# A change to a kernel

A Trainium2 kernel in raw Bass. Each change is traced through the code before it is run; then its result is given, and at the end why.

## The inputs

The reference program's inputs, by name, type and shape:

~~~text
x: float32 [32, 128, 128]
cond_1024: float32 [32, 128]
L0_cond_Wx: float32 [128, 512]
L0_cond_Wh: float32 [128, 512]
L0_cond_b: float32 [512]
L0_ffn_norm_weight: float32 [128]
L0_ffn_router_w: float32 [8, 128]
L0_ffn_sw1: float32 [128, 512]
L0_ffn_sb1: float32 [512]
L0_ffn_sw2: float32 [512, 128]
L0_ffn_sb2: float32 [128]
L0_ffn_ew1: float32 [8, 128, 512]
L0_ffn_eb1: float32 [8, 512]
L0_ffn_ew2: float32 [8, 512, 128]
L0_ffn_eb2: float32 [8, 128]
~~~

## The kernel

This version passes the check below. Parts that the changes do not touch are left out, as marked.

~~~python
import concourse.bass as bass
from concourse import mybir
from contextlib import ExitStack
F32 = mybir.dt.float32
F32R = mybir.dt.float32r
I32 = mybir.dt.int32
BF16 = mybir.dt.bfloat16
F16 = mybir.dt.float16
ALU = mybir.AluOpType
ACT = mybir.ActivationFunctionType
AX = mybir.AxisListType
N = 32
T = 128
D = 128
HID = 512
E = 8
X = E + 1
KT = HID // 128
GATES = 4
GS = 128 // N
# ... lines 21 to 27 stand in the diff
ZB = 3
OPEN = LAG + 1
OPEN_WEIGHT = 1
WRING = 5
RING = 6
H_SCALE = 2.0 ** 12
WH_SCALE = 2.0 ** 14
WH_LEAST = 2.0 ** -40
EPS_RMS = 1e-8
EPS_TOP = 1e-6
ROW_B1 = 0
ROW_B2 = ROW_B1 + TILES
# ... lines 40 to 45 stand in the diff
class Segment:
    def __init__(self, ffn, lstm, base, start=LEAD, lead=LEAD, last=False, has_final=True):
# ... lines 48 to 59 stand in the diff
        for l in self.steps:
            if self.transposes_x(l):
                self.spare.append("x_next")
            if l == self.stats_at:
# ... lines 64 to 66 left out
            if l == start + 1 and ffn is not None:
                self.spare.append("comb")
            if l == start + 3 and has_final:
                self.spare.append("final")
    def tiles_at(self, l):
# ... lines 72 to 78 stand in the diff
    def held_back(self, l):
        return [j for j in self.first_layer(l)[-1:] if j < TILES - 1]
    def beside(self, l):
        return self.held_back(l - 1) + ([2] if self.ffn is not None and l == self.start else [])
    def taken_on(self, l):
        opened = range(3, OPEN) if self.ffn is not None and l == self.start else []
        return [*opened, *(j for j in self.first_layer(l) if j not in self.held_back(l))]
    def weighed_at(self, l):
        return [j // KT - 1 for j in self.tiles_at(l) if j >= KT and j % KT == 0]
# ... lines 88 to 107 stand in the diff
        def sb(name, shape, dt=F32):
            return ctx.enter_context(nc.sbuf_tensor(name, shape, dt))
# ... lines 110 to 113 left out
        x_chunk = sb("x_chunk", [128, GS, D])
        x_t = sb("x_t", [D, TOK])
        x_res = sb("x_res", [128, GS, D])
        out_sb = sb("out_sb", [128, GS, D])
# ... lines 118 to 130 left out
        hs = sb("hs", [128, (STEPS + LEAD) * N])
# ... lines 132 to 139 left out
        nw_scaled = sb("nw_scaled", [128, 1])
        rw_scaled = sb("rw_scaled", [128, E])
        ident, ones = sb("ident", [128, 128]), sb("ones", [128, 1])
        before = sb("before", [128, E, E])
        minus_half = sb("minus_half", [128, NG])
        stats = sb("stats", [128, NG, 1 + 3 * E])
        raw_logits = sb("raw_logits", [128, NG, E])
        var, rms = sb("var", [128, NG]), sb("rms", [128, NG])
        logits, probs = sb("logits", [128, NG, E]), sb("probs", [128, NG, E])
        above, equal = sb("above", [128, NG, E, E]), sb("equal", [128, NG, E, E])
# ... lines 150 to 158 stand in the diff
        w_hi = sb("w_hi", [128, X, 2, HID], F32R)
        w_lo = sb("w_lo", [128, X, 2, HID], F32R)
        h_full = [sb(f"h_full{s}", [128, TOK]) for s in range(RING)]
        h_hi = [sb(f"h_hi{s}", [128, TOK], F32R) for s in range(RING)]
        h_lo = [sb(f"h_lo{s}", [128, TOK], F32R) for s in range(RING)]
        weighted = [sb(f"weighted{s}", [128, TOK]) for s in range(2)]
        acc = sb("acc", [128, TOK])
        summed = sb("summed", [128, TOK])
        gate_ps = [ps(f"gate_ps{s}") for s in range(2)]
        z_ps = [ps(f"z_ps{s}") for s in range(ZB)]
        eo_ps = [ps(f"eo_ps{s}") for s in range(2)]
        spare_ps = ps("spare_ps")
# ... lines 171 to 174 left out
        s_w = [sem(f"w_dma{x_}") for x_ in range(X)]
        s_x = sem("x_chunk_dma")
        s_given_in = sem("given_dma")
        s_res = sem("x_res_dma")
        s_out = sem("out_dma")
# ... lines 180 to 184 left out
        s_bias = sem("bias_in_bank")
# ... lines 186 to 189 left out
        s_spare = sem("spare_written")
        s_spare_read = sem("spare_read")
# ... lines 192 to 201 left out
        s_w_hi = sem("w_hi_done")
        s_w_split = sem("w_split_done")
        s_z = sem("z_done")
        s_hf = sem("h_full_done")
        s_hi = sem("h_hi_done")
        s_lo = sem("h_lo_done")
        s_l2 = sem("h_used")
        s_wt = sem("weighted_done")
        s_acc = sem("acc_done")
        s_sq = sem("h_sq_done")
        s_copied = sem("lead_copied")
        s_raw = sem("raw_logits_done")
        s_var = sem("var_done")
        s_rms = sem("rms_done")
        s_logits = sem("logits_done")
        s_probs = sem("probs_done")
        s_route = sem("route_step")
        s_xhi = sem("xn_hi_done")
        s_xlo = sem("xn_lo_done")
        s_comb = sem("comb_done")
        s_total = sem("total_done")
        s_norm = sem("comb_step")
        s_masked = sem("ties_masked")
# ... lines 225 to 231 stand in the diff
        PARAM_STEPS = 7
        block = ctx.enter_context(nc.Block())
# ... lines 234 to 269 stand in the diff
            sp.dma_start(given[0:N, :], cond).then_inc(s_given_in, 16)
            sp.dma_start(given[N:, :], b.rearrange("(g p) -> g p", p=128)).then_inc(s_given_in, 16)
            load_x(0)
            for r, src in rows:
                sp.dma_start(params_in[r:r + src.shape[0], :], src).then_inc(s_params_in, 16)
            def load_expert(n):
                w1, w2 = (sw1, sw2) if n == 0 else (ew1[n - 1], ew2[n - 1])
                sp.dma_start(w_raw[n % WRING][:, 0, :], w1).then_inc(s_w[n], 16)
                sp.dma_start(w_raw[n % WRING][:, 1, :].rearrange("p (j o) -> p j o", j=KT),
                             w2.rearrange("(j p) o -> p j o", p=128)).then_inc(s_w[n], 16)
            for n in range(WRING):
                load_expert(n)
            def segment(g):
                if not g.tail and not g.last:
                    sp.wait_ge(s_spare, g.use("x_first") + 1 if g.first else g.base)
                    load_x(g.lstm + 1)
# ... lines 286 to 305 stand in the diff
            sp.wait_ge(s_spare_read, FINAL_USE + 1)
            store(CHUNKS - 1)
            sp.wait_ge(s_out, 16 * CHUNKS)
        @block.gpsimd
        def _(pool):
# ... lines 311 to 323 left out
            ordered(nc.gpsimd.affine_select(out=before[:, :, :], in_=before[:, :, :], compare_op=ALU.is_gt,
                                            fill=0.0, base=0, pattern=[[1, E], [-1, E]], channel_multiplier=0))
            nc.gpsimd.memset(minus_half[:, :], -0.5).then_inc(s_consts, 1)
            pool.wait_ge(s_consts, 3)
            def segment(g):
# ... lines 329 to 364 stand in the diff
            act.dma_start(wh_raw[:, :], Wh).then_inc(s_wh_in, 16)
# ... lines 366 to 378 stand in the diff
            nc.scalar.mul(wx[:, 0:S], wx_raw[:, 0:S], unit[:, UNIT_WX_HALF:UNIT_WX_HALF + 1])
            nc.scalar.mul(wx[:, S:], wx_raw[:, S:], unit[:, UNIT_WX:UNIT_WX + 1]).then_inc(s_wx, 1)
# ... lines 381 to 383 left out
            def squares(g, k):
                act.wait_ge(s_hs, g.step(GS * (k + 1)))
                if k == 0 and not g.first:
                    act.wait_ge(s_copied, g.lstm)
# ... lines 388 to 400 stand in the diff
                        s = g.step(l)
                        act.wait_ge(s_gates, s + 1)
# ... lines 403 to 410 stand in the diff
                        relu(g.ffn, j)
                    if g.opens(l) and not g.first:
                        relu(g.lstm, 0)
# ... lines 414 to 430 stand in the diff
            run(act, segment)
        @block.vector
        def _(dve):
# ... lines 434 to 443 left out
            nc.vector.tensor_reduce(row_max[:, :], wh_raw[:, :], AX.X, ALU.max, apply_absolute_value=True).then_inc(s_row_max, 1)
# ... lines 445 to 450 left out
            for column, factor in ((UNIT_WH, WH_SCALE), (UNIT_WH_HALF, WH_SCALE / 2), (UNIT_WX, WH_SCALE * H_SCALE),
                                   (UNIT_WX_HALF, WH_SCALE * H_SCALE / 2)):
                nc.vector.tensor_scalar(unit[:, column:column + 1], wh_top_inv[:, :], factor, None, ALU.mult).then_inc(s_unit, 1)
            nc.vector.tensor_scalar(unit[:, UNIT_TANH:UNIT_TANH + 1], wh_top[:, :], 1.0 / (WH_SCALE * H_SCALE), None, ALU.mult).then_inc(s_unit, 1)
# ... lines 455 to 457 left out
            nc.vector.tensor_scalar(b_cols[:, GATES - 1:], eo_ps[1][:, N + GATES - 1:N + GATES], unit[:, UNIT_WX:UNIT_WX + 1], None, ALU.mult).then_inc(s_bcols, 1)
# ... lines 459 to 462 left out
            nc.vector.tensor_scalar(h_init[:, :], eo_ps[1][:, 0:N], H_SCALE, None, ALU.mult).then_inc(s_given, 1)
            dve.wait_ge(s_wh, 1)
            wh_step(nc.vector.tensor_copy(wh_parts[:, 0, :], wh[:, :]))
            nc.vector.tensor_tensor(wh_parts[:, 1, :], wh[:, :], wh_parts[:, 0, :], ALU.subtract).then_inc(s_wh, 1)
            def prepare_params(l):
                if l == 1:
                    dve.wait_ge(s_spare, intro.use("params") + 1)
                    nc.vector.tensor_copy(params[:, :], spare_ps[:, 0:ROWS]).then_inc(s_spare_read, 1)
                    dve.wait_ge(s_spare_read, intro.use("params") + 1)
# ... lines 472 to 478 left out
                if l == 4:
                    param_step(nc.vector.tensor_tensor(rw_rest[:, 1, :], rw_rest[:, 0, :], rw_parts[:, 1, :], ALU.subtract))
# ... lines 481 to 542 stand in the diff
                        take_spare(g, l)
                    if g.has_step(l):
# ... lines 545 to 549 left out
                        nc.vector.scalar_tensor_tensor(uv[:, :, :], now[:, 0:2, :], 1.0, now[:, 3:5, :], ALU.add, ALU.mult).then_inc(s_uv, 1)
                        dve.wait_ge(s_uv, s + 1)
                        nc.vector.scalar_tensor_tensor(nxt[:, GATES, :], uv[:, 1, :], 0.5, uv[:, 0, :], ALU.mult, ALU.add).then_inc(s_c, 1)
                        nc.vector.tensor_scalar(o_scaled[:, :], now[:, 2, :], 1.0, H_SCALE / 2, ALU.add, ALU.mult).then_inc(s_o, 1)
# ... lines 554 to 562 left out
                    if g.has_step(l):
                        dve.wait_ge(s_tanh_c, s + 1)
                        dve.wait_ge(s_o, s + 1)
                        cols = slice(l * N, (l + 1) * N)
                        nc.vector.tensor_tensor(h_a[:, cols], o_scaled[:, :], tanh_c[:, :], ALU.mult).then_inc(s_ha, 1)
                        nc.vector.tensor_tensor(hs[:, cols], o_scaled[:, :], tanh_c[:, :], ALU.mult).then_inc(s_hs, 1)
                        dve.wait_ge(s_hs, s + 1)
                        nc.vector.tensor_tensor(h_b[:, cols], hs[:, cols], h_a[:, cols], ALU.subtract).then_inc(s_h, 1)
                    if g.first:
                        take_spare(g, l)
                    if l == g.start + 3 and g.has_final:
# ... lines 574 to 596 stand in the diff
                    for n in g.weighed_at(l):
                        weigh(g.ffn, n)
                    if g.opens(l):
                        for j in range(0 if g.first else 1, 2):
                            split(g.lstm, j)
# ... lines 602 to 608 stand in the diff
            def to_spare(g_use):
                wait(pe, s_spare_read, g_use)
# ... lines 611 to 624 stand in the diff
                bank = gate_ps[(l // GS) % 2]
                if g.first and l == 0:
                    pe.wait_ge(s_wh, 1)
                    pe.wait_ge(s_given, 1)
                    for k in range(GATES):
                        c0 = k * 128
                        last = nc.tensor.matmul(bank[:, c0:c0 + N], wh[:, k * D:(k + 1) * D], h_init[:, :], start=False, stop=False,
                                                skip_group_check=True)
                    last.then_inc(s_gates, 1)
# ... lines 634 to 637 left out
                cols = slice(prev * N, (prev + 1) * N)
                wait(pe, s_ha, s)
                for h, parts in ((h_a, (0, 1)), (h_b, (0,))):
                    for k in range(GATES):
                        c0 = k * 128 + (l % GS) * N
                        for w in parts:
                            if h is h_b and k == 0 and w == 0:
                                wait(pe, s_h, s)
                            last = nc.tensor.matmul(bank[:, c0:c0 + N], wh_parts[:, w, k * D:(k + 1) * D], h[:, cols], start=False,
# ... lines 647 to 684 stand in the diff
                    pe.wait_ge(s_consts, 1)
                    for bank in gate_ps:
                        last = nc.tensor.matmul(bank[:, :], opener[:, 0:128], opener[:, :], start=True, stop=True)
                    last.then_inc(s_opened, 1)
                    pe.wait_ge(s_consts, 2)
                    pe.wait_ge(s_row_max, 1)
                    nc.tensor.transpose(eo_ps[0][:, 0:128], row_max[:, 0:1].broadcast_to([128, 128]), ident[:, :]).then_inc(s_setup_ps, 1)
                    pe.wait_ge(s_given_in, 32)
                    nc.tensor.transpose(eo_ps[1][:, 0:N + GATES], given[:, :], ident[0:N + GATES, 0:N + GATES]).then_inc(s_setup_ps, 1)
                    transpose_x(0, g.use("x_first"))
# ... lines 695 to 701 stand in the diff
                    if g.first and l == 0:
                        pe.wait_ge(s_params_in, 6 * 16)
                        to_spare(g.use("params"))
                        nc.tensor.transpose(spare_ps[:, 0:ROWS], params_in[:, :], ident[0:ROWS, 0:ROWS]).then_inc(s_spare, 1)
# ... lines 706 to 716 stand in the diff
                        if OPEN <= j + LAG < TILES:
                            layer1(g.ffn, j + LAG)
                        layer2(g, j)
# ... lines 720 to 733 stand in the diff
                            nc.tensor.matmul(spare_ps[:, c0 + 1:c0 + 1 + 3 * E], h_a[:, cols], parts, start=True, stop=False)
                            last = nc.tensor.matmul(spare_ps[:, c0 + 1:c0 + 1 + 3 * E], h_b[:, cols], parts, start=False, stop=True)
                        last.then_inc(s_spare, 1)
# ... lines 737 to 743 stand in the diff
            run(pe, segment)
            final(CHUNKS - 1, FINAL_USE)
# ... lines 746 to 765 left out
~~~

## The check

Each version is built for the chip and then run in the instruction-level simulator with its race detector on. The run must end, and the outputs must be finite and agree with the reference within bounds. A version can fail by a data race, a semaphore race, a deadlock, NaN or inf, wrong values, a read of memory that it has not written, or a refusal by the build. The simulator fills memory that was never written with NaN and refuses most reads of bytes that still belong to an earlier tile.

## Change 1, to the kernel above

~~~diff
--- before.py
+++ after.py
@@ -21,7 +21,7 @@
 STEPS = 16
 TOK = STEPS * N
 NG = STEPS // GS
-CHUNKS = T // STEPS
+CHUNKS = T // STEPS + 1
 TILES = X * KT
 LEAD = 4
 LAG = 3
@@ -40,6 +40,16 @@
 ROW_NW = ROW_B2 + X
 ROW_RW = ROW_NW + 1
 ROWS = ROW_RW + E
+def steps_in(c):
+    return STEPS // 2 if isinstance(c, int) and c in (0, CHUNKS - 1) else STEPS
+def tokens(c):
+    return steps_in(c) * N
+def groups(c):
+    return steps_in(c) // GS
+def first_step(c):
+    return 0 if isinstance(c, int) and c == 0 else c * STEPS - STEPS // 2
+def first_group(c):
+    return 0 if isinstance(c, int) and c == 0 else c * NG - NG // 2
 def wait(eng, sem, value):
     if not isinstance(value, int) or value > 0:
         eng.wait_ge(sem, value)
@@ -48,12 +58,15 @@
         self.ffn, self.lstm, self.base = ffn, lstm, base
         self.first, self.last, self.tail = ffn is None, last, lstm is None
         self.has_final = has_final
-        self.start, self.end = start, STEPS + lead
-        self.before = STEPS + start
+        self.size = STEPS if lstm is None else steps_in(lstm)
+        self.start, self.end = start, self.size + lead
+        self.before = (steps_in(ffn) if ffn is not None else 0) + start
         self.steps = range(start, self.end)
-        self.stats_at, self.scale_at = (None, None) if self.tail else (STEPS, STEPS + 1)
+        self.stats_at, self.scale_at = (None, None) if self.tail else (self.size, self.size + 1)
         later = 0 if self.first else 1
-        self.take_stats_at, self.take_scale_at = (None, None) if self.tail else (STEPS + later, STEPS + 1 + later)
+        self.take_stats_at, self.take_scale_at = (None, None) if self.tail else (self.size + later, self.size + 1 + later)
+        self.copy_at = start + 1 if start < LEAD or self.size < STEPS else 2 * GS
+        self.squares_at = [STEPS - 6, STEPS - 4, STEPS - 2, STEPS] if self.size == STEPS else [self.size - 2, self.size]
         self.spare = []
         if self.first:
             self.spare += ["x_first", "params"]
@@ -72,7 +85,8 @@
         if self.ffn is None or l < self.start:
             return range(0)
         work = [j + sum(OPEN <= k + LAG < TILES for k in range(j)) for j in range(TILES)]
-        per_step = (2 * TILES - OPEN + OPEN_WEIGHT) / (self.end - self.start)
+        n = self.end - self.start
+        per_step = max((2 * TILES - OPEN + OPEN_WEIGHT) / n, (work[TILES - LAG - 1] + 1) / (n - 1))
         return [j for j in range(TILES) if int(work[j] / per_step) == l - self.start]
     def first_layer(self, l):
         return [j + LAG for j in self.tiles_at(l) if OPEN <= j + LAG < TILES]
@@ -88,20 +102,20 @@
     def opens(self, l):
         return not self.tail and l == self.end - 1
     def has_step(self, l):
-        return not self.tail and not (self.last and l >= STEPS)
+        return not self.tail and not (self.last and l >= self.size)
     def transposes_x(self, l):
-        return not self.tail and not self.last and l == STEPS - GS
+        return not self.tail and not self.last and l == self.size - GS
     def starts_gates(self, l):
-        return not self.tail and l % GS == 1 and not (self.last and l // GS + 1 >= NG)
+        return not self.tail and l % GS == 1 and not (self.last and l // GS + 1 >= self.size // GS)
     def primes(self, l):
         k = l // GS + 1
-        if self.tail or (self.last and k >= NG) or l % GS not in (2, 3):
+        if self.tail or (self.last and k >= self.size // GS) or l % GS not in (2, 3):
             return None
         return k, range(0, 2) if l % GS == 2 else range(2, GATES)
     def use(self, name):
         return self.base + self.spare.index(name)
     def step(self, l):
-        return self.lstm * STEPS + l
+        return first_step(self.lstm) + l
 def adaln_ffn_kernel(nc, x, cond, Wx, Wh, b, nw, rw, sw1, sb1, sw2, sb2, ew1, eb1, ew2, eb2, out):
     ctx = ExitStack()
     with ctx:
@@ -150,9 +164,9 @@
         rank, chosen = sb("rank", [128, NG, E]), sb("chosen", [128, NG, E])
         total_eps, eps_top, minus_one = (sb(name, [128, NG]) for name in ("total_eps", "eps_top", "minus_one"))
         total, total_inv = sb("total", [128, NG]), sb("total_inv", [128, NG])
-        comb = sb("comb", [128, E, NG])
+        comb = sb("comb", [128, E * NG])
         comb_rows = sb("comb_rows", [E * NG, 128])
-        comb_bc = sb("comb_bc", [128, E, TOK])
+        comb_bc = sb("comb_bc", [128, E * TOK])
         xn = sb("xn", [128, TOK])
         xn_hi, xn_lo = sb("xn_hi", [128, TOK], F32R), sb("xn_lo", [128, TOK], F32R)
         w_raw = [sb(f"w_raw{x_}", [128, 2, HID]) for x_ in range(WRING)]
@@ -225,7 +239,6 @@
         s_row = sem("comb_rows_dma")
         s_bc = [sem(f"comb_bc_dma{s}") for s in range(2)]
         ROUTE = 4
-        SQUARES_AT = [STEPS - 6, STEPS - 4, STEPS - 2, STEPS]
         UNITS = 9
         UNIT_WH, UNIT_WH_HALF, UNIT_WX, UNIT_WX_HALF, UNIT_TANH = range(5)
         WH_STEPS = 3
@@ -234,36 +247,43 @@
         FIRST_LEAD = 2
         intro = Segment(None, 0, 0, start=0, lead=FIRST_LEAD, has_final=False)
         early = Segment(0, 1, len(intro.spare), start=FIRST_LEAD, has_final=False)
-        loop_base = early.base + len(early.spare)
-        loop_uses = len(Segment(1, 2, 0).spare)
-        LOOP_END = CHUNKS - 2
+        second = Segment(1, 2, early.base + len(early.spare))
+        loop_base = second.base + len(second.spare)
+        loop_uses = len(second.spare)
+        LOOP_START, LOOP_END = 2, CHUNKS - 3
         def looped(i):
-            return Segment(i, i + 1, (i - 1) * loop_uses + loop_base)
-        late = Segment(CHUNKS - 2, CHUNKS - 1, loop_base + (LOOP_END - 1) * loop_uses, last=True)
+            return Segment(i, i + 1, (i - LOOP_START) * loop_uses + loop_base)
+        peeled = Segment(LOOP_END, LOOP_END + 1, loop_base + (LOOP_END - LOOP_START) * loop_uses)
+        late = Segment(CHUNKS - 2, CHUNKS - 1, peeled.base + len(peeled.spare), last=True)
         outro = Segment(CHUNKS - 1, None, late.base + len(late.spare))
         FINAL_USE = outro.base + len(outro.spare)
         def run(eng, segment):
             segment(intro)
             segment(early)
-            with eng.Fori(1, LOOP_END) as i:
+            segment(second)
+            with eng.Fori(LOOP_START, LOOP_END) as i:
                 segment(looped(i))
+            segment(peeled)
             segment(late)
             segment(outro)
         comb_dram = nc.dram_tensor("comb_scratch", (CHUNKS, E * TOK), F32, kind="Internal").ap()
-        def by_step(tile):
-            return tile[:, :].rearrange("p (g t n) -> p g t n", g=NG, t=GS)
-        def by_group(tile):
-            return tile[:, :].rearrange("p (t n g) -> p g t n", t=GS, n=N)
-        x_by_chunk = x.rearrange("n (c g t) d -> c n g (t d)", g=NG, t=GS)
-        out_by_chunk = out.rearrange("n (c g t) d -> c n g (t d)", g=NG, t=GS)
+        def by_step(tile, c):
+            return tile[:, 0:tokens(c)].rearrange("p (g t n) -> p g t n", t=GS, n=N)
+        def by_group(tile, c):
+            return tile[:, 0:tokens(c)].rearrange("p (t n g) -> p g t n", t=GS, n=N)
+        def chunk_of(a, c):
+            if steps_in(c) < STEPS:
+                return a[:, first_step(c):first_step(c) + steps_in(c), :].rearrange("n (g t) d -> n g (t d)", t=GS)
+            whole = a[:, STEPS // 2:T - STEPS // 2, :].rearrange("n (c g t) d -> c n g (t d)", g=NG, t=GS)
+            return whole[c - 1]
         @block.sync
         def _(sp):
             def load_x(c):
-                sp.dma_start(x_chunk[:, :, :].rearrange("p t d -> p (t d)"), x_by_chunk[c]).then_inc(s_x, 16)
+                sp.dma_start(x_chunk[0:N * groups(c), :, :].rearrange("p t d -> p (t d)"), chunk_of(x, c)).then_inc(s_x, 16)
             def load_residual(c):
-                sp.dma_start(x_res[:, :, :].rearrange("p t d -> p (t d)"), x_by_chunk[c]).then_inc(s_res, 16)
+                sp.dma_start(x_res[0:N * groups(c), :, :].rearrange("p t d -> p (t d)"), chunk_of(x, c)).then_inc(s_res, 16)
             def store(c):
-                sp.dma_start(out_by_chunk[c], out_sb[:, :, :].rearrange("p t d -> p (t d)")).then_inc(s_out, 16)
+                sp.dma_start(chunk_of(out, c), out_sb[0:N * groups(c), :, :].rearrange("p t d -> p (t d)")).then_inc(s_out, 16)
             rows = [(ROW_B1, sb1.rearrange("(j p) -> j p", p=128)), (ROW_B1 + KT, eb1.rearrange("e (j p) -> (e j) p", p=128)),
                     (ROW_B2, sb2.rearrange("(a p) -> a p", a=1)), (ROW_B2 + 1, eb2),
                     (ROW_NW, nw.rearrange("(a p) -> a p", a=1)), (ROW_RW, rw)]
@@ -286,20 +306,21 @@
                 for l in g.steps:
                     if l == g.start + 1 and g.ffn is not None:
                         sp.wait_ge(s_spare_read, g.use("comb") + 1)
-                        sp.dma_start(comb_dram[g.ffn].rearrange("(r t) -> r t", t=128), comb_rows[:, :]).then_inc(s_row, 16)
+                        rows, half_width = E * groups(g.ffn), E // 2 * tokens(g.ffn)
+                        sp.dma_start(comb_dram[g.ffn, 0:rows * 128].rearrange("(r t) -> r t", t=128), comb_rows[0:rows, :]).then_inc(s_row, 16)
                         sp.wait_ge(s_row, (g.ffn + 1) * 16)
                         for half in range(2):
                             wait(sp, s_wt, g.ffn * X - (0 if half else E // 2))
-                            sp.dma_start(comb_bc[:, half * E // 2:(half + 1) * E // 2, :].rearrange("p e t -> p (e t)"),
-                                         comb_dram[g.ffn, half * E // 2 * TOK:(half + 1) * E // 2 * TOK].partition_broadcast(128)
+                            part = slice(half * half_width, (half + 1) * half_width)
+                            sp.dma_start(comb_bc[:, part], comb_dram[g.ffn, part].partition_broadcast(128)
                                          ).then_inc(s_bc[half], 16)
                     if l == g.start + 3 and g.ffn is not None:
                         if g.has_final:
                             sp.wait_ge(s_spare_read, g.use("final") + 1)
                             store(g.ffn - 1)
                         load_residual(g.ffn)
-                    n = WRING + l // 2 - 1
-                    if g.first and l % 2 == 0 and WRING <= n < X:
+                    n = WRING + l
+                    if g.first and n < X:
                         sp.wait_ge(s_w_split, 2 * (n - WRING + 1))
                         load_expert(n)
             run(sp, segment)
@@ -329,36 +350,40 @@
                 for l in g.steps:
                     if l == g.take_stats_at:
                         pool.wait_ge(s_var, g.lstm + 1)
-                        nc.gpsimd.tensor_tensor(rms[:, :], var[:, :], minus_half[:, :], ALU.pow).then_inc(s_rms, 1)
+                        ng = groups(g.lstm)
+                        nc.gpsimd.tensor_tensor(rms[:, 0:ng], var[:, 0:ng], minus_half[:, 0:ng], ALU.pow).then_inc(s_rms, 1)
                         pool.wait_ge(s_rms, g.lstm + 1)
                         pool.wait_ge(s_raw, g.lstm + 1)
-                        nc.gpsimd.tensor_tensor(logits[:, :, :], raw_logits[:, :, :],
-                                                rms[:, :].unsqueeze(2).broadcast_to([128, NG, E]), ALU.mult).then_inc(s_logits, 1)
+                        nc.gpsimd.tensor_tensor(logits[:, 0:ng, :], raw_logits[:, 0:ng, :],
+                                                rms[:, 0:ng].unsqueeze(2).broadcast_to([128, ng, E]), ALU.mult).then_inc(s_logits, 1)
                     if l == g.start and g.ffn is not None:
                         pool.wait_ge(s_total, g.ffn + 1)
-                        nc.gpsimd.tensor_tensor(total_eps[:, :], total[:, :], eps_top[:, :], ALU.add).then_inc(s_norm, 1)
+                        ng = groups(g.ffn)
+                        nc.gpsimd.tensor_tensor(total_eps[:, 0:ng], total[:, 0:ng], eps_top[:, 0:ng], ALU.add).then_inc(s_norm, 1)
                         pool.wait_ge(s_norm, g.ffn * 2 + 1)
-                        nc.gpsimd.tensor_tensor(total_inv[:, :], total_eps[:, :], minus_one[:, :], ALU.pow).then_inc(s_norm, 1)
+                        nc.gpsimd.tensor_tensor(total_inv[:, 0:ng], total_eps[:, 0:ng], minus_one[:, 0:ng], ALU.pow).then_inc(s_norm, 1)
                         pool.wait_ge(s_norm, g.ffn * 2 + 2)
-                        nc.gpsimd.tensor_tensor(comb[:, :, :].rearrange("p e g -> p g e"), chosen[:, :, :],
-                                                total_inv[:, :].unsqueeze(2).broadcast_to([128, NG, E]), ALU.mult).then_inc(s_comb, 1)
+                        nc.gpsimd.tensor_tensor(comb[:, 0:E * ng].rearrange("p (e g) -> p g e", e=E), chosen[:, 0:ng, :],
+                                                total_inv[:, 0:ng].unsqueeze(2).broadcast_to([128, ng, E]), ALU.mult).then_inc(s_comb, 1)
                     for n in g.weighed_at(l):
                         if n > 0:
                             pool.wait_ge(s_wt, g.ffn * X + n + 1)
                             wait(pool, s_acc, g.ffn * E + n - 1)
-                            nc.gpsimd.tensor_tensor(acc[:, :], acc[:, :], weighted[n % 2][:, :], ALU.add).then_inc(s_acc, 1)
+                            width = tokens(g.ffn)
+                            nc.gpsimd.tensor_tensor(acc[:, 0:width], acc[:, 0:width], weighted[n % 2][:, 0:width], ALU.add).then_inc(s_acc, 1)
                     if g.opens(l):
                         pool.wait_ge(s_route, g.lstm * ROUTE + 2)
-                        nc.gpsimd.tensor_tensor(equal[:, :, :, :], equal[:, :, :, :],
-                                                before[:, :, :].unsqueeze(1).broadcast_to([128, NG, E, E]), ALU.mult).then_inc(s_masked, 1)
+                        ng = groups(g.lstm)
+                        nc.gpsimd.tensor_tensor(equal[:, 0:ng, :, :], equal[:, 0:ng, :, :],
+                                                before[:, :, :].unsqueeze(1).broadcast_to([128, ng, E, E]), ALU.mult).then_inc(s_masked, 1)
                         pool.wait_ge(s_masked, g.lstm * 2 + 1)
-                        nc.gpsimd.tensor_tensor(above[:, :, :, :], above[:, :, :, :], equal[:, :, :, :], ALU.add).then_inc(s_masked, 1)
+                        nc.gpsimd.tensor_tensor(above[:, 0:ng, :, :], above[:, 0:ng, :, :], equal[:, 0:ng, :, :], ALU.add).then_inc(s_masked, 1)
                     if l == g.end - 1 and g.ffn is not None and not g.tail:
                         pool.wait_ge(s_wt, (g.ffn + 1) * X)
                         pool.wait_ge(s_acc, (g.ffn + 1) * E - 1)
                         if g.has_final:
                             pool.wait_ge(s_spare, g.use("final") + 1)
-                        nc.gpsimd.tensor_tensor(by_group(summed), by_step(acc), by_step(weighted[(X - 1) % 2]), ALU.add).then_inc(s_acc, 1)
+                        nc.gpsimd.tensor_tensor(by_group(summed, g.ffn), by_step(acc, g.ffn), by_step(weighted[(X - 1) % 2], g.ffn), ALU.add).then_inc(s_acc, 1)
             run(pool, segment)
         @block.scalar
         def _(act):
@@ -366,13 +391,13 @@
             act.dma_start(wx_raw[:, :], Wx).then_inc(s_wx_in, 16)
             act.wait_ge(s_consts, 2)
             nc.scalar.mul(gates[0][:, GATES, :], ident[:, 0:N], 0.0).then_inc(s_zero_c, 1)
-            def evacuate_x(use):
+            def evacuate_x(c, use):
                 act.wait_ge(s_spare, use + 1)
-                nc.scalar.copy(by_step(x_t), by_group(spare_ps)).then_inc(s_spare_read, 1)
+                nc.scalar.copy(by_step(x_t, c), by_group(spare_ps, c)).then_inc(s_spare_read, 1)
             def start_gates(group):
                 nc.scalar.copy(gate_ps[group % 2][:, :].rearrange("p (g c) -> p g c", g=GATES),
                                b_cols[:, :].unsqueeze(2).broadcast_to([128, GATES, 128])).then_inc(s_bias, 1)
-            evacuate_x(intro.use("x_first"))
+            evacuate_x(0, intro.use("x_first"))
             act.wait_ge(s_wx_in, 16)
             act.wait_ge(s_unit, UNITS)
             S = (GATES - 1) * D
@@ -388,13 +413,13 @@
                 cols = slice(k * 128, (k + 1) * 128)
                 nc.scalar.activation(h_sq[:, cols], hs[:, cols], ACT.Square).then_inc(s_sq, 1)
             def relu(c, j):
-                J = c * TILES + j
+                J, width = c * TILES + j, tokens(c)
                 act.wait_ge(s_z, J + 1)
                 wait(act, s_l2, J - RING + 1)
                 bias = params[:, ROW_B1 + j:ROW_B1 + j + 1]
                 if j % 2 == 0:
-                    nc.scalar.activation(h_hi[j % RING][:, :], z_ps[j % ZB][:, :], ACT.Relu, bias=bias)
-                nc.scalar.activation(h_full[j % RING][:, :], z_ps[j % ZB][:, :], ACT.Relu, bias=bias).then_inc(s_hf, 1)
+                    nc.scalar.activation(h_hi[j % RING][:, 0:width], z_ps[j % ZB][:, 0:width], ACT.Relu, bias=bias)
+                nc.scalar.activation(h_full[j % RING][:, 0:width], z_ps[j % ZB][:, 0:width], ACT.Relu, bias=bias).then_inc(s_hf, 1)
             def segment(g):
                 for l in g.steps:
                     if g.has_step(l):
@@ -403,8 +428,8 @@
                         nc.scalar.activation(gates[l % 2][:, 0:GATES, :],
                                              gate_ps[(l // GS) % 2][:, :].rearrange("p (g t n) -> p g t n", g=GATES, n=N)[:, :, l % GS, :],
                                              ACT.Tanh, scale=unit[:, UNIT_TANH:UNIT_TANH + 1]).then_inc(s_gates_act, 1)
-                    if not g.tail and l in SQUARES_AT:
-                        squares(g, SQUARES_AT.index(l))
+                    if not g.tail and l in g.squares_at:
+                        squares(g, g.squares_at.index(l))
                     if g.starts_gates(l):
                         start_gates(l // GS + 1)
                     for j in g.beside(l):
@@ -414,17 +439,17 @@
                     if g.has_step(l):
                         act.wait_ge(s_c, s + 1)
                         nc.scalar.activation(tanh_c[:, :], gates[(l + 1) % 2][:, GATES, :], ACT.Tanh, scale=0.5).then_inc(s_tanh_c, 1)
-                    if g.first and l < 2 * X:
-                        n, w = l // 2, l % 2
-                        act.wait_ge(s_w[n], 32)
-                        nc.scalar.copy(w_hi[:, n, w, :], w_raw[n % WRING][:, w, :]).then_inc(s_w_hi, 1)
+                    if g.first and l < X:
+                        act.wait_ge(s_w[l], 32)
+                        for w in range(2):
+                            nc.scalar.copy(w_hi[:, l, w, :], w_raw[l % WRING][:, w, :]).then_inc(s_w_hi, 1)
                     if g.transposes_x(l):
-                        evacuate_x(g.use("x_next"))
+                        evacuate_x(g.lstm + 1, g.use("x_next"))
                     for j in g.taken_on(l):
                         relu(g.ffn, j)
                     if l == g.scale_at:
                         act.wait_ge(s_logits, g.lstm + 1)
-                        nc.scalar.activation(probs[:, :, :], logits[:, :, :], ACT.Sigmoid).then_inc(s_probs, 1)
+                        nc.scalar.activation(probs[:, 0:groups(g.lstm), :], logits[:, 0:groups(g.lstm), :], ACT.Sigmoid).then_inc(s_probs, 1)
                     if g.opens(l):
                         for j in range(0 if g.first else 1, 2):
                             relu(g.lstm, j)
@@ -481,62 +506,69 @@
                     last = param_step(nc.vector.tensor_copy(rw_parts[:, 2, :], rw_rest[:, 1, :]))
                     assert last == PARAM_STEPS
             def split(c, j):
-                J = c * TILES + j
+                J, width = c * TILES + j, tokens(c)
                 dve.wait_ge(s_hf, J + 1)
                 if j % 2:
-                    nc.vector.tensor_copy(h_hi[j % RING][:, :], h_full[j % RING][:, :]).then_inc(s_hi, 1)
+                    nc.vector.tensor_copy(h_hi[j % RING][:, 0:width], h_full[j % RING][:, 0:width]).then_inc(s_hi, 1)
                     dve.wait_ge(s_hi, c * (TILES // 2) + j // 2 + 1)
-                nc.vector.tensor_tensor(h_lo[j % RING][:, :], h_full[j % RING][:, :],
-                                        h_hi[j % RING][:, :].bitcast(F32), ALU.subtract).then_inc(s_lo, 1)
+                nc.vector.tensor_tensor(h_lo[j % RING][:, 0:width], h_full[j % RING][:, 0:width],
+                                        h_hi[j % RING][:, 0:width].bitcast(F32), ALU.subtract).then_inc(s_lo, 1)
             def weigh(c, n):
                 dve.wait_ge(s_l2, c * TILES + (n + 1) * KT)
+                width = tokens(c)
                 b2 = params[:, ROW_B2 + n:ROW_B2 + n + 1]
                 if n == 0:
                     wait(dve, s_acc, c * E)
-                    nc.vector.tensor_scalar(acc[:, :], eo_ps[0][:, :], b2, None, ALU.add).then_inc(s_wt, 1)
+                    nc.vector.tensor_scalar(acc[:, 0:width], eo_ps[0][:, 0:width], b2, None, ALU.add).then_inc(s_wt, 1)
                 else:
                     dve.wait_ge(s_bc[(n - 1) // (E // 2)], (c + 1) * 16)
                     wait(dve, s_acc, c * E + n - 2)
-                    nc.vector.scalar_tensor_tensor(weighted[n % 2][:, :], eo_ps[n % 2][:, :], b2, comb_bc[:, n - 1, :],
+                    nc.vector.scalar_tensor_tensor(weighted[n % 2][:, 0:width], eo_ps[n % 2][:, 0:width], b2,
+                                                   comb_bc[:, (n - 1) * width:n * width],
                                                    ALU.add, ALU.mult).then_inc(s_wt, 1)
             def final(ffn, use):
                 dve.wait_ge(s_spare, use + 1)
                 dve.wait_ge(s_res, 16 * (ffn + 1))
                 wait(dve, s_out, 16 * ffn)
-                nc.vector.tensor_tensor(out_sb[:, :, :], spare_ps[:, :].rearrange("p (t d) -> p t d", t=GS),
-                                        x_res[:, :, :], ALU.add).then_inc(s_spare_read, 1)
+                rows = N * groups(ffn)
+                nc.vector.tensor_tensor(out_sb[0:rows, :, :], spare_ps[0:rows, :].rearrange("p (t d) -> p t d", t=GS),
+                                        x_res[0:rows, :, :], ALU.add).then_inc(s_spare_read, 1)
             def split_xn(g):
                 c = g.lstm
                 dve.wait_ge(s_spare_read, g.use("scale") + 1)
                 wait(dve, s_z, c * TILES)
-                nc.vector.tensor_copy(xn_hi[:, :], xn[:, :]).then_inc(s_xhi, 1)
+                nc.vector.tensor_copy(xn_hi[:, 0:tokens(c)], xn[:, 0:tokens(c)]).then_inc(s_xhi, 1)
                 dve.wait_ge(s_xhi, c + 1)
-                nc.vector.tensor_tensor(xn_lo[:, :], xn[:, :], xn_hi[:, :].bitcast(F32), ALU.subtract).then_inc(s_xlo, 1)
+                nc.vector.tensor_tensor(xn_lo[:, 0:tokens(c)], xn[:, 0:tokens(c)], xn_hi[:, 0:tokens(c)].bitcast(F32), ALU.subtract).then_inc(s_xlo, 1)
             def compare(c):
                 dve.wait_ge(s_probs, c + 1)
-                other = probs[:, :, :].unsqueeze(2).broadcast_to([128, NG, E, E])
-                own = probs[:, :, :].unsqueeze(3).broadcast_to([128, NG, E, E])
-                nc.vector.tensor_tensor(above[:, :, :, :], other, own, ALU.is_gt).then_inc(s_route, 1)
-                nc.vector.tensor_tensor(equal[:, :, :, :], other, own, ALU.is_equal).then_inc(s_route, 1)
+                ng = groups(c)
+                other = probs[:, 0:ng, :].unsqueeze(2).broadcast_to([128, ng, E, E])
+                own = probs[:, 0:ng, :].unsqueeze(3).broadcast_to([128, ng, E, E])
+                nc.vector.tensor_tensor(above[:, 0:ng, :, :], other, own, ALU.is_gt).then_inc(s_route, 1)
+                nc.vector.tensor_tensor(equal[:, 0:ng, :, :], other, own, ALU.is_equal).then_inc(s_route, 1)
             def rank_probs(c):
                 dve.wait_ge(s_masked, (c + 1) * 2)
-                nc.vector.tensor_reduce(rank[:, :, :], above[:, :, :, :], AX.X, ALU.add).then_inc(s_route, 1)
+                nc.vector.tensor_reduce(rank[:, 0:groups(c), :], above[:, 0:groups(c), :, :], AX.X, ALU.add).then_inc(s_route, 1)
             def choose(c):
                 dve.wait_ge(s_route, c * ROUTE + 3)
-                nc.vector.scalar_tensor_tensor(chosen[:, :, :], rank[:, :, :], 1.5, probs[:, :, :], ALU.is_lt, ALU.mult).then_inc(s_route, 1)
+                ng = groups(c)
+                nc.vector.scalar_tensor_tensor(chosen[:, 0:ng, :], rank[:, 0:ng, :], 1.5, probs[:, 0:ng, :], ALU.is_lt, ALU.mult).then_inc(s_route, 1)
                 dve.wait_ge(s_route, (c + 1) * ROUTE)
-                nc.vector.tensor_reduce(total[:, :], chosen[:, :, :], AX.X, ALU.add).then_inc(s_total, 1)
+                nc.vector.tensor_reduce(total[:, 0:ng], chosen[:, 0:ng, :], AX.X, ALU.add).then_inc(s_total, 1)
             def take_spare(g, l):
                 if l == g.take_stats_at:
                     dve.wait_ge(s_spare, g.use("stats") + 1)
-                    nc.vector.tensor_copy(stats[:, :, :], spare_ps[:, 0:NG * (1 + 3 * E)].rearrange("p (g k) -> p g k", g=NG)).then_inc(s_spare_read, 1)
+                    ng = groups(g.lstm)
+                    nc.vector.tensor_copy(stats[:, 0:ng, :], spare_ps[:, 0:ng * (1 + 3 * E)].rearrange("p (g k) -> p g k", g=ng)).then_inc(s_spare_read, 1)
                     dve.wait_ge(s_spare_read, g.use("stats") + 1)
-                    nc.vector.tensor_scalar(var[:, :], stats[:, :, 0], 1.0 / (D * H_SCALE * H_SCALE), EPS_RMS, ALU.mult, ALU.add).then_inc(s_var, 1)
-                    nc.vector.tensor_reduce(raw_logits[:, :, :], stats[:, :, 1:].rearrange("p g (k e) -> p g e k", k=3),
+                    nc.vector.tensor_scalar(var[:, 0:ng], stats[:, 0:ng, 0], 1.0 / (D * H_SCALE * H_SCALE), EPS_RMS, ALU.mult, ALU.add).then_inc(s_var, 1)
+                    nc.vector.tensor_reduce(raw_logits[:, 0:ng, :], stats[:, 0:ng, 1:].rearrange("p g (k e) -> p g e k", k=3),
                                             AX.X, ALU.add).then_inc(s_raw, 1)
                 if l == g.take_scale_at:
                     dve.wait_ge(s_spare, g.use("scale") + 1)
-                    nc.vector.scalar_tensor_tensor(xn[:, :], hs[:, 0:TOK], nw_scaled[:, 0:1], spare_ps[:, :], ALU.mult, ALU.mult).then_inc(s_spare_read, 1)
+                    width = tokens(g.lstm)
+                    nc.vector.scalar_tensor_tensor(xn[:, 0:width], hs[:, 0:width], nw_scaled[:, 0:1], spare_ps[:, 0:width], ALU.mult, ALU.mult).then_inc(s_spare_read, 1)
             def segment(g):
                 for l in g.steps:
                     if not g.first:
@@ -574,23 +606,24 @@
                         final(g.ffn - 1, g.use("final"))
                     if g.first:
                         prepare_params(l)
-                    if g.first and l < 2 * X:
-                        n, w = l // 2, l % 2
-                        dve.wait_ge(s_w_hi, l + 1)
-                        nc.vector.tensor_tensor(w_lo[:, n, w, :], w_raw[n % WRING][:, w, :], w_hi[:, n, w, :].bitcast(F32), ALU.subtract).then_inc(s_w_split, 1)
+                    if g.first and l < X:
+                        for w in range(2):
+                            dve.wait_ge(s_w_hi, 2 * l + w + 1)
+                            nc.vector.tensor_tensor(w_lo[:, l, w, :], w_raw[l % WRING][:, w, :], w_hi[:, l, w, :].bitcast(F32), ALU.subtract).then_inc(s_w_split, 1)
                     if l == g.start + 1 and g.ffn is not None:
                         dve.wait_ge(s_spare, g.use("comb") + 1)
-                        nc.vector.tensor_copy(comb_rows[:, :], spare_ps[0:E * NG, 0:128]).then_inc(s_spare_read, 1)
+                        rows = E * groups(g.ffn)
+                        nc.vector.tensor_copy(comb_rows[0:rows, :], spare_ps[0:rows, 0:128]).then_inc(s_spare_read, 1)
                     for j in g.taken_on(l):
                         split(g.ffn, j)
                     if l == g.take_scale_at:
                         split_xn(g)
                         if g.first:
                             compare(g.lstm)
-                    if l == 2 * GS and not g.first and not g.tail:
+                    if l == g.copy_at and not g.first and not g.tail:
                         dve.wait_ge(s_h, g.step(l))
                         for state in (h_a, h_b, hs):
-                            last = nc.vector.tensor_copy(state[:, 0:g.start * N], state[:, TOK:TOK + g.start * N])
+                            last = nc.vector.tensor_copy(state[:, 0:g.start * N], state[:, tokens(g.ffn):tokens(g.ffn) + g.start * N])
                         last.then_inc(s_copied, 1)
                     if l == g.start and g.ffn is not None:
                         choose(g.ffn)
@@ -602,7 +635,8 @@
             run(dve, segment)
             dve.wait_ge(s_acc, CHUNKS * E - 1)
             dve.wait_ge(s_wt, CHUNKS * X)
-            nc.vector.tensor_tensor(by_group(summed), by_step(acc), by_step(weighted[(X - 1) % 2]), ALU.add).then_inc(s_acc, 1)
+            nc.vector.tensor_tensor(by_group(summed, CHUNKS - 1), by_step(acc, CHUNKS - 1),
+                                    by_step(weighted[(X - 1) % 2], CHUNKS - 1), ALU.add).then_inc(s_acc, 1)
             final(CHUNKS - 1, FINAL_USE)
         @block.tensor
         def _(pe):
@@ -611,14 +645,15 @@
             def transpose_x(c, use):
                 pe.wait_ge(s_x, 16 * (c + 1))
                 to_spare(use)
+                rows = N * groups(c)
                 for t in range(GS):
-                    last = nc.tensor.transpose(spare_ps[:, t * 128:(t + 1) * 128], x_chunk[:, t, :], ident[:, :])
+                    last = nc.tensor.transpose(spare_ps[:, t * rows:(t + 1) * rows], x_chunk[0:rows, t, :], ident[0:rows, 0:rows])
                 last.then_inc(s_spare, 1)
-            def prime(group, which):
+            def prime(group, place, which):
                 bank = gate_ps[group % 2]
                 for k in which:
                     nc.tensor.matmul(bank[:, k * 128:(k + 1) * 128], wx[:, k * D:(k + 1) * D],
-                                     x_t[:, (group % NG) * 128:(group % NG + 1) * 128], start=False, stop=False,
+                                     x_t[:, place * 128:(place + 1) * 128], start=False, stop=False,
                                      skip_group_check=True)
             def lstm_step(g, l):
                 s = g.step(l)
@@ -647,38 +682,39 @@
                                                     stop=(l % GS == GS - 1), skip_group_check=True)
                 last.then_inc(s_gates, 1)
             def layer1(c, j):
-                J = c * TILES + j
+                J, width = c * TILES + j, tokens(c)
                 n, k = j // KT, j % KT
                 if j == 0:
                     pe.wait_ge(s_xlo, c + 1)
                 wait(pe, s_hf, J - ZB + 1)
                 if isinstance(c, int) and c == 0 and k == 0:
                     pe.wait_ge(s_w_split, 2 * n + 1)
-                z, cols = z_ps[j % ZB][:, :], slice(k * 128, (k + 1) * 128)
-                nc.tensor.matmul(z, w_hi[:, n, 0, cols], xn_hi[:, :], start=True, stop=False)
-                nc.tensor.matmul(z, w_lo[:, n, 0, cols], xn_hi[:, :], start=False, stop=False)
-                nc.tensor.matmul(z, w_hi[:, n, 0, cols], xn_lo[:, :], start=False, stop=True).then_inc(s_z, 1)
+                z, cols = z_ps[j % ZB][:, 0:width], slice(k * 128, (k + 1) * 128)
+                nc.tensor.matmul(z, w_hi[:, n, 0, cols], xn_hi[:, 0:width], start=True, stop=False)
+                nc.tensor.matmul(z, w_lo[:, n, 0, cols], xn_hi[:, 0:width], start=False, stop=False)
+                nc.tensor.matmul(z, w_hi[:, n, 0, cols], xn_lo[:, 0:width], start=False, stop=True).then_inc(s_z, 1)
             def layer2(g, j):
-                J = g.ffn * TILES + j
+                J, width = g.ffn * TILES + j, tokens(g.ffn)
                 n, k = j // KT, j % KT
                 pe.wait_ge(s_lo, J + 1)
                 if k == 0:
                     wait(pe, s_wt, g.ffn * X + (n - 1 if n else 0))
                 if isinstance(g.ffn, int) and g.ffn == 0 and k == 0:
                     pe.wait_ge(s_w_split, 2 * n + 2)
-                eo, cols = eo_ps[n % 2][:, :], slice(k * 128, (k + 1) * 128)
-                nc.tensor.matmul(eo, w_hi[:, n, 1, cols], h_hi[j % RING][:, :], start=(k == 0), stop=False)
-                nc.tensor.matmul(eo, w_lo[:, n, 1, cols], h_hi[j % RING][:, :], start=False, stop=False)
-                nc.tensor.matmul(eo, w_hi[:, n, 1, cols], h_lo[j % RING][:, :], start=False, stop=(k == KT - 1)).then_inc(s_l2, 1)
-            def broadcast_columns(src):
-                for k in range(NG):
+                eo, cols = eo_ps[n % 2][:, 0:width], slice(k * 128, (k + 1) * 128)
+                nc.tensor.matmul(eo, w_hi[:, n, 1, cols], h_hi[j % RING][:, 0:width], start=(k == 0), stop=False)
+                nc.tensor.matmul(eo, w_lo[:, n, 1, cols], h_hi[j % RING][:, 0:width], start=False, stop=False)
+                nc.tensor.matmul(eo, w_hi[:, n, 1, cols], h_lo[j % RING][:, 0:width], start=False, stop=(k == KT - 1)).then_inc(s_l2, 1)
+            def broadcast_columns(src, n):
+                for k in range(n):
                     last = nc.tensor.transpose(spare_ps[:, k * 128:(k + 1) * 128], src(k).broadcast_to([128, 128]), ident[:, :])
                 last.then_inc(s_spare, 1)
             def final(ffn, use):
                 pe.wait_ge(s_acc, E * (ffn + 1))
                 to_spare(use)
+                rows = N * groups(ffn)
                 for k in range(GS):
-                    last = nc.tensor.transpose(spare_ps[:, k * 128:(k + 1) * 128], summed[:, k * 128:(k + 1) * 128], ident[:, :])
+                    last = nc.tensor.transpose(spare_ps[0:rows, k * 128:(k + 1) * 128], summed[:, k * rows:(k + 1) * rows], ident[:, :])
                 last.then_inc(s_spare, 1)
             def segment(g):
                 if g.first:
@@ -695,7 +731,7 @@
                     pe.wait_ge(s_wx, 1)
                     pe.wait_ge(s_bias, 1)
                     wait(pe, s_spare_read, g.use("x_first") + 1)
-                    prime(0, range(GATES))
+                    prime(0, 0, range(GATES))
                 for l in g.steps:
                     if g.has_step(l):
                         lstm_step(g, l)
@@ -706,11 +742,12 @@
                     if g.transposes_x(l):
                         transpose_x(g.lstm + 1, g.use("x_next"))
                     if g.primes(l):
-                        if l == STEPS - GS + 2:
+                        if l == g.size - GS + 2:
                             wait(pe, s_spare_read, g.use("x_next") + 1)
                         if l % GS == 2:
-                            pe.wait_ge(s_bias, g.lstm * NG + l // GS + 2)
-                        prime(*g.primes(l))
+                            pe.wait_ge(s_bias, first_group(g.lstm) + l // GS + 2)
+                        k, which = g.primes(l)
+                        prime(k, k if k < groups(g.lstm) else k - groups(g.lstm), which)
                     if l == g.start + 3 and g.has_final:
                         final(g.ffn - 1, g.use("final"))
                     for j in g.tiles_at(l):
@@ -720,14 +757,14 @@
                     if l == g.start + 1 and g.ffn is not None:
                         pe.wait_ge(s_comb, g.ffn + 1)
                         to_spare(g.use("comb"))
-                        nc.tensor.transpose(spare_ps[0:E * NG, 0:128], comb[:, :, :].rearrange("p e g -> p (e g)"), ident[:, :]).then_inc(s_spare, 1)
+                        nc.tensor.transpose(spare_ps[0:E * groups(g.ffn), 0:128], comb[:, 0:E * groups(g.ffn)], ident[:, :]).then_inc(s_spare, 1)
                     if l == g.stats_at:
-                        pe.wait_ge(s_sq, NG * (g.lstm + 1))
+                        pe.wait_ge(s_sq, first_group(g.lstm) + groups(g.lstm))
                         if g.first:
                             pe.wait_ge(s_consts, 3)
                             pe.wait_ge(s_params, PARAM_STEPS)
                         to_spare(g.use("stats"))
-                        for q in range(NG):
+                        for q in range(groups(g.lstm)):
                             cols, c0 = slice(q * 128, (q + 1) * 128), q * (1 + 3 * E)
                             nc.tensor.matmul(spare_ps[:, c0:c0 + 1], h_sq[:, cols], ones[:, :], start=True, stop=True)
                             parts = rw_parts[:, :, :].rearrange("p k e -> p (k e)")
@@ -737,7 +774,7 @@
                     if l == g.scale_at:
                         pe.wait_ge(s_rms, g.lstm + 1)
                         to_spare(g.use("scale"))
-                        broadcast_columns(lambda k: rms[:, k:k + 1])
+                        broadcast_columns(lambda k: rms[:, k:k + 1], groups(g.lstm))
                     if g.opens(l):
                         for j in range(OPEN):
                             layer1(g.lstm, j)
~~~

### Trace

1. Hunks in order.
- Constants: CHUNKS 8→9, helpers `steps_in`, `tokens`, `groups`, `first_step`, `first_group`.
- Segment: `size`, `before`, stats/scale places, `copy_at`, `squares_at`; `tiles_at` gets a new `per_step`.
- `comb`, `comb_bc` become flat.
- Segments: `second` and `peeled` added, loop runs 2..5.
- SP: chunk views, comb DMAs, one expert load per step.
- Pool: widths.
- ACT: `evacuate_x(c, use)`, widths, two weight copies per step.
- DVE: widths, both `w_lo` halves per step, comb rows, state copy at `copy_at`.
- PE: row counts, prime's place, layer widths, s_bias and s_sq targets.

2. Chunk arithmetic. CHUNKS=9; sizes 8, 7×16, 8 sum to 128. Segments (ffn, lstm) are intro (None,0), early (0,1), second (1,2), loop i=2..5, peeled (6,7), late (7,8), outro (8,None). `load_x` covers 0, 1, 2, 3, 4..7, 8. Short chunks appear only in segments with integer indices, so `isinstance(c, int)` picks them correctly. The whole-chunk view is `a[:, 8:120]`, 112 steps, indexed `c - 1`: 0..6. Closed.

3. Short-chunk layouts. `x_chunk[0:64]` holds n*2+g; four transposes with `ident[0:64, 0:64]` write 64 columns each of `spare_ps`, column t*64+n*2+g, which matches `"p (t n g) -> p g t n"` with g=2. The final transposes write `spare_ps[0:64, ...]` from 64 columns of `summed`, the same order as `x_res[0:64]`. Closed.

4. Gates. Intro runs l=0..9. Starts at l=1, 5, 9 are groups 1, 2, 3; primes at l=2,3 take place 1, at l=6,7 group 2 takes place 0 of chunk 1, after the x_next wait at l=6. Early begins at l=2 and primes k=1. Its s_bias target is 2+0+2=4, after four starts (groups 0..3). Late makes no start (l=5 gives 2>=2); peeled primed k=5 in bank 1, read by late l=4..7. s_sq targets 2, 6, ..., 30+2=32 match. Closed.

5. Does the state copy destroy live columns? Early writes column block 8 at l=8, so the source blocks 8 and 9 must be copied before that. `copy_at` is 3 there, with s_h>=11. Late copies blocks 16..19 at l=5, and `squares` k=0 at l=6 waits s_copied>=8, the eighth copy. h_sq reuse follows the DVE's earlier stats read. Closed.

6. Weights. At l=0..8 ACT makes both halves (s_w_hi reaches 2l+2), DVE waits 2l+w+1, and SP loads expert 5+l after s_w_split>=2(l+1). Slot 0 is released by both of expert 0's splits. Closed.

7. `comb_bc` reuse. For chunk 1, half 0 covers columns 0:2048, while chunk 0's experts 5..8 were at 1024:2048. The wait `g.ffn * X - E // 2` gives only 5. Can DMA overwrite live weights? SP first waits `s_spare_read` for second's comb copy, a DVE instruction placed after the whole of early. The expert-8 `weigh` call is in left-out lines, but experts 5..7 are visibly earlier, and `run(dve, segment)` is followed by `dve.wait_ge(s_acc, CHUNKS * E - 1)` and `dve.wait_ge(s_wt, CHUNKS * X)`, so each chunk's weighing is likely inside its segment. The Trainium skill's TensorE page states that DVE is strict FIFO. Closed.

8. Tile distribution. work[0]=0, work[j]=2j-1 for 1<=j<=33, then j+32. For n=16, per_step=max(69/16, 64/15)=4.3125, as before: relative step 0 has tiles 0..2 and step 1 has 3,4. Early, n=18, uses 3.83: again 0..2, then 3,4.
Late has start=4, end=8+4=12, n=8: max(69/8, 64/7)=9.143. Tiles are: l=4: 0..5 (work[5]=9); l=5: 6..9 (work[9]=17, 17/9.143=1.86); l=6: 10..14; l=7: 15..18; l=8: 19..23; l=9: 24..27; l=10: 28..32; l=11: 33..35.

9. Late, l=4. first_layer is 4..8, held back is 8. `taken_on` is 3..7, `beside` is 2. PE layer2(5) needs split(5), which DVE performs in `taken_on(4)`; nothing at l=4 blocks that on PE work after the tiles. `weigh(ffn, 0)` follows. This step completes.

10. Late, l=5. first_layer is 9,10,11,12; held back 12; `beside(5)` is [8]; `taken_on(5)` is 9,10,11.
PE order: the tiles loop, with `layer1(g.ffn, j + LAG)` and `layer2(g, j)`, comes first; only afterwards `if l == g.start + 1`, wait s_comb, and the comb transpose with `.then_inc(s_spare, 1)`.
PE must therefore execute layer2(9) before the comb transpose. layer2(9) has `pe.wait_ge(s_lo, J + 1)`, J=7*36+9=261, value 262.
DVE order at l=5: step and beside split(8), bringing s_lo to 261; then `dve.wait_ge(s_spare, g.use("comb") + 1)`, the comb_rows copy, and only after it `for j in g.taken_on(l): split(g.ffn, j)`, where split(9) is first.

11. Can either wait be met otherwise? s_spare rises once per spare use on PE; comb is late's first use (final is l=7, stats l=8), so the value g.base+1 needs exactly the transpose behind layer2(9). s_lo is raised only by `split`, and split(9) is behind the comb wait. `relu(9)` on ACT may finish, but raises s_hf, not s_lo. The left-out DVE lines before the h step could not take tile 9 in `beside`, since that list is [8]. PE waits for DVE and DVE waits for PE.

12. Check against a healthy segment. For n=16, l=5 has tiles 3 and 4, whose splits were taken at l=4 (`taken_on(4)` = 3, 4). The comb transpose is then reachable. Early at l=3 is the same. The fault belongs to late's dense schedule only.

13. Remaining places. s_wt waits in late: tile 12 at l=6 needs weigh(1), from tile 8 at l=5; tiles 20..23 share l=8 without reaching 24. The only other dense pair, tiles 28 and 32 at l=10, has 32 last with its layer1(35) issued before layer2(32). No second cycle there. The final forecast does not need these.

14. Weighing. Chunk layouts, copies and counters close; no earlier race or illegal operand appears. Late l=5 has a circular wait on every schedule: PE layer2(9) wants s_lo=262, DVE wants the comb transpose first. The forecast is a deadlock.

Verdict before the run: it deadlocks (chance of passing: 4 in 100).

### Result

The version deadlocked.

~~~text
DeadlockException: Deadlock detected!
simulate(): machine quiescent with 21 timeline(s) still parked — deadlock:
  core 0 I-1638: parked on SemWait { wait: SyncWait { sync_type: semaphore, id: 130, ant_name: Some("gates_summed"), wait_mode: sem_ge_imm, wait_value: Some(127), wait_reg: None }, receive_overhead_ns: 8 }
  core 0 I-183: parked on SemWait { wait: SyncWait { sync_type: semaphore, id: 129, ant_name: Some("spare_read"), wait_mode: sem_ge_imm, wait_value: Some(40), wait_reg: None }, receive_overhead_ns: 0 }
  core 0 I-3822: parked on SemWait { wait: SyncWait { sync_type: semaphore, id: 128, ant_name: Some("spare_written"), wait_mode: sem_ge_imm, wait_value: Some(40), wait_reg: None }, receive_overhead_ns: 7 }
[cut]
~~~

## Trying a fix

Steps 10 and 11 found this. Late's base is 5+4+5+4*5+5=39, so `spare_written` 40 is the Vector engine's comb wait and `spare_read` 40 the store queue's; `gates_summed` 127 is likely step 120+6. Splitting before the comb copy frees layer2(9). The message is cut.

~~~diff
--- before.py
+++ after.py
@@ -611,10 +611,10 @@
                             dve.wait_ge(s_w_hi, 2 * l + w + 1)
                             nc.vector.tensor_tensor(w_lo[:, l, w, :], w_raw[l % WRING][:, w, :], w_hi[:, l, w, :].bitcast(F32), ALU.subtract).then_inc(s_w_split, 1)
+                    for j in g.taken_on(l):
+                        split(g.ffn, j)
                     if l == g.start + 1 and g.ffn is not None:
                         dve.wait_ge(s_spare, g.use("comb") + 1)
                         rows = E * groups(g.ffn)
                         nc.vector.tensor_copy(comb_rows[0:rows, :], spare_ps[0:rows, 0:128]).then_inc(s_spare_read, 1)
-                    for j in g.taken_on(l):
-                        split(g.ffn, j)
                     if l == g.take_scale_at:
                         split_xn(g)
~~~

At l=5 the splits 9, 10 and 11 need only layer1 work that precedes the comb transpose, so layer2(9) can run and the transpose follows. weigh(1) still comes after the comb copy. Ring reuse stays guarded by the `s_l2` wait in `relu`. At l=10, layer1(35) precedes layer2(32), so `split_xn` and then weigh(6) can finish. Left-out placements of `compare` and the last `weigh`, and races seen only in a full run, remain the risk. Chance of passing: 82 in 100.

The patched version passed the check.

The run confirms the cycle and its cure by one reorder; the patched version was not run on a chip. It keeps the change whole, but in each segment with an `ffn` the comb copy now follows that step's splits. PE's comb transpose before its tile loop is another place, untried. The forecast's "need only layer1 work" is false: relu(11) also waits for layer2(5), issued at l=4. The wait `act.wait_ge(s_gates, s + 1)` is printed and gives 127 at l=6; that `s_gates` bears the name `gates_summed` rests on left-out lines. The Tensor engine's own wait for `s_lo` 262 is not in the printed part of the message; it follows from the code, and the patched run agrees with it.

## Why change 1 failed

The rule comes from the code: an in-order queue must not wait for a handshake before it has produced what the other queue needs to reach that handshake. Before the change, `late` had 16 steps; tiles 3 and 4 at l=5 had been split at l=4, which hid the order of the comb copy and `taken_on`. A chip would hang too; the Trainium skill's page "Debugging Trainium Hangs" lists unsatisfiable semaphore waits as a cause.

The trace in hindsight. The forecast was right, and steps 10 and 11 decided it. Step 13 is false in "The only other dense pair, tiles 28 and 32 at l=10": l=4 also holds two group-opening tiles, 0 and 4. It is harmless, since tile 4 asks only for `s_wt` of the previous chunks. Step 7 inferred where expert 8 is weighed from left-out lines. The patched version keeps that place and the layouts of step 3 and passes, which agrees with both without testing either alone.

To carry over. When the work per step becomes denser, as when a segment is shortened, list the tiles per step. For every tile issued before a handshake on one engine, check that whatever the other engine makes for it is made before that engine's matching wait.
